# A change to a kernel

A Trainium2 kernel in Tile for eight cores. Each change is traced through the code before it is run; then its result is given, and at the end why.

## The inputs

From the reference program:

~~~python
kernel_name = 'mk_adaln_d1_jaxref_r4_8b40f5'
~~~

The reference program's inputs, by name, type and shape, before any split over the cores:

~~~text
L0_attn_x: bfloat16 [4, 1024, 256]
L0_attn_Wq: bfloat16 [256, 256]
L0_attn_bq: bfloat16 [256]
L0_attn_Wk: bfloat16 [256, 256]
L0_attn_bk: bfloat16 [256]
L0_attn_Wv: bfloat16 [256, 256]
L0_attn_bv: bfloat16 [256]
L0_ffn_gate_w: bfloat16 [256, 8]
L0_ffn_dense_1_w: bfloat16 [8, 1024, 256]
L0_ffn_dense_1_b: bfloat16 [8, 1024]
L0_ffn_dense_2_w: bfloat16 [8, 256, 512]
L0_ffn_dense_2_b: bfloat16 [8, 256]
L0_c: bfloat16 [4, 256]
L0_wmod: bfloat16 [256, 1536]
~~~

## The kernel

This version passes the check below. Lines that stand in the diff are not repeated here, as marked.

~~~python
import numpy as np
import ml_dtypes
from concourse import mybir
import concourse.bass as bass
from concourse.libnrt import ArmIdentity, PhysicalAddress, get_dma_mask_from_physical
BF = mybir.dt.bfloat16
F32 = mybir.dt.float32
F16 = mybir.dt.float16
U16 = mybir.dt.uint16
U32 = mybir.dt.uint32
I32 = mybir.dt.int32
A = mybir.ActivationFunctionType
OP = mybir.AluOpType
AX = mybir.AxisListType
C = 168
NS = 8 * C
GROUPS = [[0, 1, 2, 3, 4], [5, 6, 7]]
CORES = [list(range(8))]
def input_shard_spec():
    return {
        "L0_attn_x": (("core_a", "core_b"), "hbm", None),
        "L0_c": (("core_a", "core_b"), None),
        "L0_ffn_dense_1_w": ("core_a", ("core_b", "hbm"), None),
        "L0_ffn_dense_2_w": ("core_a", None, ("core_b", "hbm")),
    }
def _bf_consts():
    e = np.arange(256)
    f = np.arange(129)
    ang = 2 * np.pi * np.outer(e, f) / 256.0
    Fm = np.zeros((256, 260))
    Fm[:, 0:129] = np.cos(ang)
    Fm[:, 129] = np.cos(ang[:, 1])
    Fm[:, 130:259] = -np.sin(ang)
    Fm[:, 130] = 0.0
    Fm[:, 258] = 0.0
    Fm[:, 259] = -np.sin(ang[:, 1])
    d = np.arange(256)
    IA = 2 * np.cos(2 * np.pi * np.outer(np.arange(128), d) / 256.0)
    IA[0] = 1.0
    IB = -2 * np.sin(2 * np.pi * np.outer(np.arange(128), d) / 256.0)
    IB[0] = (-1.0) ** d
    IF = np.stack([IA, IB]) / 256.0
    p = np.arange(128)
    tri = (p[:, None] <= p[None, :]).astype(float)
    tris = (p[:, None] < p[None, :]).astype(float)
    io = np.tile(1.0 + np.repeat(np.arange(C), 8)[None, :], (128, 1))
    bf = ml_dtypes.bfloat16
    return (Fm.reshape(2, 128, 260).transpose(1, 0, 2).reshape(128, 520).astype(bf),
            np.concatenate([np.eye(128), tri, tris], axis=1).astype(bf),
            IF.transpose(1, 0, 2).reshape(128, 512).astype(bf), io.astype(bf))
def _h_consts():
    p = np.arange(128)
    b16 = (p[:, None] % 16 == p[None, :] % 16).astype(float)
    oj = (p[:, None] // 16 == np.arange(8)[None, :]).astype(float)
    return np.concatenate([b16, oj], axis=1).astype(np.float16)
def _f_consts():
    io8 = np.arange(8)
    ce = np.zeros((2, 8))
    inn = np.zeros((2, 8))
    zz = np.zeros((2, 8))
    for g, es in enumerate(GROUPS):
        for i, e in enumerate(es):
            ce[g, e] = i * C - len(es) * C
            inn[g, e] = 1.0
        zz[g] = len(es) * C
# ... lines 66 to 76 stand in the diff
    rank = arm.logical % 8
    dst = PhysicalAddress.from_phys(phys[0], node_id=arm.node_id_4)
    if rank == 0:
        return rank, dst, [bin(get_dma_mask_from_physical(phys[r], phys[0])).count("1") for r in range(1, 8)]
    return rank, dst, get_dma_mask_from_physical(phys[rank], phys[0])
def kernel(tc, ins, outs):
    nc = tc.nc
    x = ins["L0_attn_x"]
    with (
        tc.sbuf_pool(name="const", bufs=1) as cp,
        tc.sbuf_pool(name="work", bufs=2) as wp,
        tc.psum_pool(name="ps", bufs=1) as ps,
    ):
        def bank(shape, tag, dt=F32):
            n = int(np.prod(shape[1:]))
            t = ps.tile([128, 512 if dt == F32 else 1024], dt, name="bank%d" % tag, tag="bank%d" % tag)
            v = t[:shape[0], :n]
            if len(shape) == 3:
                v = v.rearrange("p (a b) -> p a b", a=shape[1])
            return v
        nc.scalar.preload_act_table_set("natural_log_exp_and_others")
        pid = nc.gpsimd.partition_id()
        c0, c1, c2, c3 = _bf_consts()
        xt = cp.tile([128, 4, 256], BF, name="xt")
        nc.sync.dma_start(out=xt[:], in_=x[0].rearrange("(t p) d -> p t d", p=128))
        cF = cp.tile([128, 520], BF, name="cF")
        nc.scalar.dma_start(out=cF[:], in_=nc.inline_tensor(c0, name="cFd")[:])
        wq = cp.tile([128, 3, 2, 256], BF, name="wq")
        rows = cp.tile([44, 256], BF, name="rows")
        for i, n in enumerate(["bq", "bk", "bv"]):
            nc.scalar.dma_start(out=rows[i:i + 1, :], in_=ins["L0_attn_" + n][None, :])
        nc.scalar.dma_start(out=rows[3:4, :], in_=ins["L0_c"][:, :])
        cb = cp.tile([128, 384], BF, name="cb")
        nc.sync.dma_start(out=cb[:], in_=nc.inline_tensor(c1, name="cbd")[:])
        for i, n in enumerate(["Wq", "Wk", "Wv"]):
            nc.sync.dma_start(out=wq[:, i], in_=ins["L0_attn_" + n][:, :].rearrange("(k p) d -> p k d", p=128))
        wm = cp.tile([128, 2, 1536], BF, name="wm")
        wmv = ins["L0_wmod"][:, :].rearrange("(k p) m -> p k m", p=128)
        nc.scalar.dma_start(out=wm[:, :, 0:512], in_=wmv[:, :, 0:512])
        nc.gpsimd.dma_start(out=rows[4:12, :], in_=ins["L0_ffn_dense_2_b"][:, :])
        nc.gpsimd.dma_start(out=rows[12:44, :], in_=ins["L0_ffn_dense_1_b"][:, :].rearrange("e (j c) -> (e j) c", c=256))
        w1 = cp.tile([128, 4, 2, 256], BF, name="w1")
        nc.scalar.dma_start(out=w1[:], in_=ins["L0_ffn_dense_1_w"][:, :, :].rearrange("e (f g) d -> f e g d", g=2))
        w2 = cp.tile([128, 4, 2, 128], BF, name="w2")
        nc.sync.dma_start(out=w2[:], in_=ins["L0_ffn_dense_2_w"][:, :, :].rearrange("e (t p) f -> p e t f", p=128))
        nc.sync.dma_start(out=wm[:, :, 512:1536], in_=wmv[:, :, 512:1536])
        IFt = cp.tile([128, 512], BF, name="IFt")
        nc.sync.dma_start(out=IFt[:], in_=nc.inline_tensor(c2, name="IFd")[:])
        iot = cp.tile([128, 8 * C], BF, name="iot")
        nc.sync.dma_start(out=iot[:], in_=nc.inline_tensor(c3, name="iotd")[:])
        gw = cp.tile([128, 2, 8], BF, name="gw")
        nc.gpsimd.dma_start(out=gw[:], in_=ins["L0_ffn_gate_w"][:, :].rearrange("(t p) e -> p t e", p=128))
        hc = cp.tile([128, 136], F16, name="hc")
# ... lines 130 to 138 stand in the diff
        tris = cb[:, 256:384]
        IFc = IFt[:].rearrange("p (k f) -> p k f", k=2)
        iota1 = iot[:].rearrange("p (c e) -> p c e", e=8)
        b16 = hc[:, 0:128]
        oj = hc[:, 128:136]
        io8 = fc[:, 0:8]
        ceg = fc[:, 8:24].rearrange("p (g e) -> p g e", g=2)
        ing = fc[:, 24:40].rearrange("p (g e) -> p g e", g=2)
# ... lines 147 to 152 stand in the diff
        nc.vector.memset(eps8[:], 1e-8)
        tiny = cp.tile([128, 1], F32, name="tiny")
        nc.vector.memset(tiny[:], 1e-19)
        st1 = cp.tile([128, 4, 6], F32, name="st1")
        mv1 = cp.tile([128, 4, 2], F32, name="mv1")
        for t in range(4):
            nc.vector.bn_stats(out=st1[:, t], in_=xt[:, t])
        for t in range(4):
            nc.vector.bn_aggr(out=mv1[:, t], in_=st1[:, t])
        def rstd_of(mv, n, nm):
            l = wp.tile([128, n], F32, name="lnv" + nm)
            r = cp.tile([128, n], F32, name="rstd" + nm)
            nc.scalar.activation(l[:], mv, A.Ln, bias=eps5[:])
            nc.scalar.activation(r[:], l[:], A.Exp, scale=-0.5)
            return r
        rp = bank([128, 24], 6, BF)
        for k in range(2):
            nc.tensor.transpose(rp[:, 12 * k:12 * k + 12], rows[0:12, 128 * k:128 * k + 128], ident[0:12, 0:12])
        rT = cp.tile([128, 2, 12], BF, name="rT")
        nc.vector.tensor_copy(out=rT[:], in_=rp.rearrange("p (k a) -> p k a", k=2))
        rp2 = bank([128, 2, 44], 7, BF)
        for g in range(2):
            nc.tensor.transpose(rp2[:, g], rows[0:44, g:256:2], ident[0:44, 0:44])
        b1c = cp.tile([128, 2, 32], F32, name="b1c")
        nc.vector.tensor_copy(out=b1c[:], in_=rp2[:, :, 12:44])
        b1v = cp.tile([128, 32], F32, name="b1v")
        nc.vector.tensor_scalar(out=b1v[:], in0=b1c[:, 1], scalar1=1.0, scalar2=None, op0=OP.add)
        sc = cp.tile([128, 2], BF, name="sc")
        scn = cp.tile([128, 2], F32, name="scn")
        sce = cp.tile([128, 2], F32, name="sce")
        nc.vector.tensor_scalar(out=scn[:], in0=rT[:, :, 3], scalar1=-1.0, scalar2=80.0, op0=OP.mult, op1=OP.min)
        nc.scalar.activation(sce[:], scn[:], A.Exp)
        nc.vector.tensor_scalar(out=sce[:], in0=sce[:], scalar1=1.0, scalar2=None, op0=OP.add)
        nc.vector.reciprocal(out=scn[:], in_=sce[:])
        nc.vector.tensor_tensor(out=sc[:], in0=scn[:], in1=rT[:, :, 3], op=OP.mult)
        rstd1 = rstd_of(mv1[:, :, 1], 4, "a")
        xn = cp.tile([128, 4, 256], BF, name="xn")
        for t in range(4):
            nc.vector.tensor_scalar(out=xn[:, t], in0=xt[:, t], scalar1=mv1[:, t, 0:1], scalar2=rstd1[:, t:t + 1],
                                    op0=OP.subtract, op1=OP.mult)
        Aw = cp.tile([128, 3, 2, 260], BF, name="Aw")
        for j in range(3):
            for dt in range(2):
                pa = bank([128, 260], (2 * j + dt) % 4)
                for k in range(2):
                    nc.tensor.matmul(pa, lhsT=wq[:, j, k, 128 * dt:128 * dt + 128], rhs=Fm[:, k], start=k == 0, stop=k == 1)
                if (j + dt) % 2:
                    nc.scalar.copy(Aw[:, j, dt], pa)
                else:
                    nc.vector.tensor_copy(out=Aw[:, j, dt], in_=pa)
        brow = cp.tile([1, 3, 260], BF, name="brow")
        for j in range(3):
            pb = bank([1, 260], 4 + j % 2)
            for k in range(2):
# ... lines 207 to 213 stand in the diff
                        nc.tensor.matmul(pmn[:, 2 * i + dt:2 * i + dt + 1],
                                         lhsT=wm[:, k, 256 * ch + 128 * dt:256 * ch + 128 * dt + 128],
                                         rhs=sc[:, k:k + 1], start=k == 0, stop=k == 1)
            m = cp.tile([128, len(chunks), 2], F32, name="mod" + nm)
            nc.vector.tensor_copy(out=m[:], in_=pmn.rearrange("p (a b) -> p a b", b=2))
            return m
        m1 = modcols([0, 1], "a")
        ca1 = cp.tile([128, 2], F32, name="ca1")
        nc.vector.tensor_scalar(out=ca1[:], in0=m1[:, 1], scalar1=1.0, scalar2=None, op0=OP.add)
        hT = cp.tile([128, 2, 512], BF, name="hT")
        pt = bank([128, 2, 512], 6, BF)
        for t in range(4):
            for dt in range(2):
# ... lines 227 to 238 stand in the diff
                if j == 2:
                    nc.vector.tensor_copy(out=z[:, j], in_=pz)
                else:
                    nc.scalar.copy(z[:, j], pz)
            sq = wp.tile([128, 3, 260], BF, name="sq")
            nc.vector.tensor_tensor(out=sq[:], in0=z[:], in1=z[:], op=OP.mult)
            m2 = wp.tile([128, 3, 130], BF, name="m2", bufs=4)
            nc.vector.tensor_tensor(out=m2[:], in0=sq[:, :, 0:130], in1=sq[:, :, 130:260], op=OP.add)
            lm = wp.tile([128, 3, 130], F32, name="lm", bufs=4)
            nc.scalar.activation(lm[:], m2[:], A.Ln, bias=tiny[:])
            nc.scalar.activation(lm[:], lm[:], A.Exp, scale=0.5)
            nc.scalar.activation(lm[:], lm[:], A.Ln, bias=eps8[:])
            nc.vector.tensor_tensor(out=lm[:, 1], in0=lm[:, 1], in1=lm[:, 2], op=OP.add)
            r = wp.tile([128, 2, 130], BF, name="r", bufs=4)
# ... lines 253 to 258 stand in the diff
            t2 = wp.tile([128, 2, 130], BF, name="t2", bufs=4)
            nc.vector.tensor_tensor(out=t1[:], in0=kn[:], in1=zz[:, 2, 0:1].broadcast_to([128, 2, 130]), op=OP.mult)
# ... lines 261 to 283 stand in the diff
                    nc.tensor.transpose(pw[:, o:o + 128], w1[:, i, g, 128 * dt:128 * dt + 128], ident)
            for t in range(2):
                nc.tensor.transpose(pw[:, 512 + 128 * t:640 + 128 * t], w2[:, i, t], ident)
            nc.vector.tensor_copy(out=wsend[:, i, 0:512], in_=pw[:, 0:512])
            nc.scalar.mul(wsend[:, i, 512:768], pw[:, 512:768], 1.0 / 1.702)
        for i in range(4):
            wtrans(i)
        def wgather(pieces):
            with tc.collective(replica_groups=CORES, shared_outs=[wr[:, i] for i in pieces], sems=len(pieces)) as cc:
                incs = [cc.remote_dma_broadcast_einops(wr[:, i], wsend[:, i], remote_sem=cc.sems[n], repeat="R p f -> S p R f")
                        for n, i in enumerate(pieces)]
# ... lines 295 to 322 stand in the diff
        mk = cp.tile([128, 4, 8], BF, name="mk")
        v8 = cp.tile([128, 4, 8], F32, name="v8")
# ... lines 325 to 394 stand in the diff
        ok = cp.tile([128, 4, 8], F32, name="ok")
        nc.gpsimd.tensor_scalar(out=ok[:], in0=pos[:], scalar1=float(C), scalar2=None, op0=OP.is_lt)
        s4 = [128, 4, 8]
        sl = cp.tile([128, 2, 2, 4], F32, name="sl")
        for g in range(2):
            va = cp.tile(s4, F32, name="va%d" % g)
            vb = cp.tile(s4, F32, name="vb%d" % g)
            nc.gpsimd.tensor_tensor(out=va[:], in0=pos[:], in1=ceg[:, g, None, :].broadcast_to(s4), op=OP.add)
            nc.gpsimd.tensor_tensor(out=vb[:], in0=ok[:], in1=ing[:, g, None, :].broadcast_to(s4), op=OP.mult)
            nc.gpsimd.tensor_tensor(out=va[:], in0=va[:], in1=vb[:], op=OP.mult)
            tm = cp.tile([128, 2, 4, 8], F32, name="tm%d" % g)
            for k in range(2):
                nc.gpsimd.tensor_tensor(out=tm[:, k], in0=va[:], in1=oh[:, k], op=OP.mult)
            nc.vector.tensor_reduce(out=sl[:, g], in_=tm[:], axis=AX.X, op=OP.add)
        slf = cp.tile([128, 2, 8], F32, name="slf")
        nc.gpsimd.tensor_tensor(out=slf[:], in0=sl[:].rearrange("p g k t -> p g (k t)"), in1=zg, op=OP.add)
# ... lines 411 to 421 stand in the diff
            nc.gpsimd.memset(y[:, len(es) * C:], 0.0)
            ys.append(y)
        b2g = cp.tile([128, 2, 8], F32, name="b2g")
        for k in range(2):
            nc.vector.tensor_scalar(out=b2g[:, k], in0=b2c[:, k], scalar1=gbc[:, k:k + 1], scalar2=None, op0=OP.mult)
        def disp(e0, e1):
            n = (e1 - e0) * C
            pd = [bank([128, n], 6 + q) for q in range(2)]
            for dt in range(2):
# ... lines 431 to 436 stand in the diff
        def up(e):
            i, a = e % 4, e // 4
            gsb = wp.tile([128, 4, C], BF, name="gsb", bufs=3)
            vsb = wp.tile([128, 4, C], BF, name="vsb", bufs=3)
            for jp in range(2):
                pg = bank([128, 2, C], 2 * jp)
                pv = bank([128, 2, C], 2 * jp + 1)
                for g, pb in ((0, pg), (1, pv)):
                    for jj in range(2):
                        j = 2 * jp + jj
                        for dt in range(2):
                            o = (dt * 2 + g) * 128
                            nc.tensor.matmul(pb[:, jj], lhsT=wr[:, i, 4 * a + j, o:o + 128], rhs=hg[:, dt, C * e:C * e + C], start=dt == 0, stop=dt == 1)
                for jj in range(2):
                    j = 2 * jp + jj
                    nc.scalar.activation(gsb[:, j], pg[:, jj], A.Identity, bias=b1c[:, 0, 4 * e + j:4 * e + j + 1])
                    nc.vector.tensor_scalar(out=vsb[:, j], in0=pv[:, jj], scalar1=b1v[:, 4 * e + j:4 * e + j + 1], scalar2=10.0,
                                            op0=OP.add, op1=OP.min)
            nc.vector.tensor_scalar(out=gsb[:], in0=gsb[:], scalar1=9.0, scalar2=None, op0=OP.min)
            ssb = wp.tile([128, 4, C], BF, name="ssb", bufs=3)
            nc.scalar.activation(ssb[:], gsb[:], A.Silu, scale=1.702)
            hh = wp.tile([128, 4, C], BF, name="hh", bufs=3)
            if e < 5:
                nc.vector.tensor_scalar(out=vsb[:], in0=vsb[:], scalar1=-8.0, scalar2=None, op0=OP.max)
                nc.gpsimd.tensor_tensor(out=hh[:], in0=vsb[:], in1=ssb[:], op=OP.mult)
            else:
                nc.vector.scalar_tensor_tensor(out=hh[:], in0=vsb[:], scalar=-8.0, in1=ssb[:], op0=OP.max, op1=OP.mult)
            hhs[e] = hh
        def down(e):
            i, a = e % 4, e // 4
            hh = hhs.pop(e)
            g = 0 if e in GROUPS[0] else 1
            o = GROUPS[g].index(e) * C
            py = bank([128, 2, C], 4 + e % 2)
            for dt in range(2):
                for j in range(4):
                    nc.tensor.matmul(py[:, dt], lhsT=wr[:, i, 4 * a + j, 512 + 128 * dt:640 + 128 * dt], rhs=hh[:, j], start=j == 0, stop=j == 3)
            nc.scalar.activation(ys[g][:, o:o + C, 0], py[:, 0], A.Identity, bias=b2g[:, 0, e:e + 1], scale=gbc[:, 0:1])
            nc.vector.tensor_scalar(out=ys[g][:, o:o + C, 1], in0=py[:, 1], scalar1=gbc[:, 1:2], scalar2=b2g[:, 1, e:e + 1], op0=OP.mult, op1=OP.add)
        gk = [[None, None], [None, None]]
        def gather(g):
            for k in range(2):
                gt = cp.tile([128, 512, 2], BF, name="gk%d%d" % (g, k))
# ... lines 480 to 497 stand in the diff
        for t in range(4):
            pk = bank([128, 2, 256], t)
            for k in range(2):
                for dt in range(2):
                    for g in range(2):
                        nc.tensor.matmul(pk[:, k, 128 * dt:128 * dt + 128], lhsT=gk[g][k][:, 128 * t:128 * t + 128, dt], rhs=ident,
                                         start=g == 0, stop=g == 1)
            nc.vector.scalar_tensor_tensor(out=x2[:, t], in0=pk[:, 0], scalar=wk[:, 0, t:t + 1], in1=x2[:, t], op0=OP.mult, op1=OP.add)
            nc.vector.scalar_tensor_tensor(out=ot[:, t], in0=pk[:, 1], scalar=wk[:, 1, t:t + 1], in1=x2[:, t], op0=OP.mult, op1=OP.add)
        og = cp.tile([128, 4, 8, 256], BF, name="og")
        ov = outs[0][:, :, :].rearrange("b (h t p) d -> p t (b h) d", p=128, t=4)
        with tc.collective(replica_groups=CORES, shared_outs=[og[:]], sems=4) as cc:
            for arm in tc.SwitchCoreId([mybir.EngineType.Pool, mybir.EngineType.SP], n=256):
                rank, dst, masks = _route(arm)
                if rank == 0:
                    cc.wait_entry_barrier(synchronizes=[og[:]])
                for t in range(4):
                    if rank == 0:
                        cc.wait_inc(cc.sems[t], sum(masks), acquire=[og[:, t]])
                        nc.sync.dma_start(out=ov[:, t, 0], in_=ot[:, t])
                        nc.sync.dma_start(out=ov[:, t, 1:8], in_=og[:, t, 1:8])
                    else:
                        cc.remote_dma(og[:, t, rank], ot[:, t], remote_sem=cc.sems[t], pid=dst.pnc, routing_id=dst.rid,
                                      dma_engine_mask=masks)
~~~

## The check

Each version is built for the chip and then run in the instruction-level simulator with its race detector on. The run must end, and the outputs must be finite and agree with the reference within bounds. A version can fail by a data race, a semaphore race, a deadlock, NaN or inf, wrong values, a read of memory that it has not written, or a refusal by the build. The simulator fills memory that was never written with NaN and refuses most reads of bytes that still belong to an earlier tile. Tile gives a tile its slot at its first write; tiles of one tag take their slots in the order in which the code first writes them, while other ready work may be reordered; a deadlock over slots is found when the kernel is built.

## Change 1, to the kernel above

~~~diff
--- before.py
+++ after.py
@@ -66,11 +66,14 @@
     row = np.concatenate([io8, ce.reshape(-1), inn.reshape(-1), zz.reshape(-1)])
     return np.tile(row[None, :], (128, 1)).astype(np.float32)
 def _pm_consts():
-    t = np.zeros((8, 8, 128))
-    for r in range(8):
-        if r % 2 == 1:
-            t[r, r - 1, :] = 1.0
-    return t.reshape(64, 128).astype(ml_dtypes.bfloat16)
+    t = np.zeros((8, 128, 8, 4))
+    first = np.arange(128) == 0
+    for r in range(1, 8, 2):
+        t[r, :, r - 1, 0] = 1.0
+        t[r, :, r - 1, 1] = 1.0
+        t[r, :, r - 1, 2] = first
+        t[r, :, r - 1, 3] = first - 1.0
+    return t.reshape(1024, 32).astype(np.float32)
 def _route(arm):
     base = int(arm) // 8 * 8
     phys = {ArmIdentity(base + j, n=256).logical % 8: (base + j) % 128 for j in range(8)}
@@ -130,9 +133,9 @@
         nc.gpsimd.dma_start(out=hc[:], in_=nc.inline_tensor(_h_consts(), name="hcd")[:])
         fc = cp.tile([128, 56], F32, name="fc")
         nc.gpsimd.dma_start(out=fc[:], in_=nc.inline_tensor(_f_consts(), name="fcd")[:])
-        pm = cp.tile([8, 128], BF, name="pm")
+        pm = cp.tile([128, 8, 4], F32, name="pm")
         pmd = nc.inline_tensor(_pm_consts(), name="pmd")
-        nc.gpsimd.dma_start(out=pm[:], in_=pmd[bass.ds(pid * 8, 8), :])
+        nc.gpsimd.dma_start(out=pm[:].rearrange("p r c -> p (r c)"), in_=pmd[bass.ds(pid * 128, 128), :])
         Fm = cF[:].rearrange("p (k f) -> p k f", k=2)
         ident = cb[:, 0:128]
         tri = cb[:, 128:256]
@@ -147,6 +150,13 @@
         zg = fc[:, 40:56].rearrange("p (g e) -> p g e", g=2)
         ones = cp.tile([128, 128], BF, name="ones")
         nc.vector.memset(ones[:], 1.0)
+        wide = cp.tile([128, 512], BF, name="wide")
+        nc.vector.memset(wide[:], 1.0)
+        def warm(n, dep=None):
+            pw = bank([128, 512], 7)
+            for _ in range(n):
+                nc.tensor.matmul(pw, lhsT=ones[:] if dep is None else dep, rhs=wide[:], start=True, stop=True)
+        warm(8)
         eps5 = cp.tile([128, 1], F32, name="eps5")
         nc.vector.memset(eps5[:], 1e-5)
         eps8 = cp.tile([128, 1], F32, name="eps8")
@@ -207,7 +217,7 @@
                 nc.tensor.matmul(pb, lhsT=rT[:, k, j:j + 1], rhs=Fm[:, k], start=k == 0, stop=k == 1)
             nc.scalar.copy(brow[:, j], pb)
         def modcols(chunks, nm):
-            pmn = bank([128, 2 * len(chunks)], 5)
+            pmn = bank([128, 2 * len(chunks)], 3)
             for i, ch in enumerate(chunks):
                 for dt in range(2):
                     for k in range(2):
@@ -227,12 +237,45 @@
                 nc.tensor.transpose(pt[:, dt, 128 * t:128 * t + 128], xn[:, t, 128 * dt:128 * dt + 128], ident)
         nc.vector.tensor_scalar(out=hT[:, 0], in0=pt[:, 0], scalar1=ca1[:, 0:1], scalar2=m1[:, 0, 0:1], op0=OP.mult, op1=OP.add)
         nc.scalar.activation(hT[:, 1], pt[:, 1], A.Identity, bias=m1[:, 0, 1:2], scale=ca1[:, 1:2])
+        m2c = modcols([3, 4, 5], "b")
+        cb1 = cp.tile([128, 2], F32, name="cb1")
+        nc.vector.tensor_scalar(out=cb1[:], in0=m2c[:, 1], scalar1=1.0, scalar2=None, op0=OP.add)
+        def gclamp(out, g, shape, nm):
+            s = cp.tile(shape, F32, name="gs" + nm)
+            a = cp.tile(shape, F32, name="ga" + nm)
+            nc.vector.tensor_scalar(out=s[:], in0=g, scalar1=0.0, scalar2=2.0, op0=OP.is_ge, op1=OP.mult)
+            nc.vector.scalar_tensor_tensor(out=a[:], in0=s[:], scalar=-1.0, in1=g, op0=OP.add, op1=OP.mult)
+            nc.vector.tensor_scalar(out=a[:], in0=a[:], scalar1=0.25, scalar2=None, op0=OP.max)
+            nc.vector.scalar_tensor_tensor(out=out, in0=s[:], scalar=-1.0, in1=a[:], op0=OP.add, op1=OP.mult)
+        gbc = cp.tile([128, 2], F32, name="gbc")
+        gclamp(gbc[:], m2c[:, 2], [128, 2], "b")
+        b2c = cp.tile([128, 2, 8], F32, name="b2c")
+        nc.vector.tensor_copy(out=b2c[:], in_=rT[:, :, 4:12])
+        pga = bank([128, 256], 2)
+        for k in range(2):
+            nc.tensor.matmul(pga, lhsT=sc[:, k:k + 1].broadcast_to([128, 128]), rhs=wm[:, k, 512:768], start=k == 0, stop=k == 1)
+        gar = cp.tile([128, 256], F32, name="gar")
+        gclamp(gar[:], pga, [128, 256], "a")
+        IFg = cp.tile([128, 2, 256], BF, name="IFg")
+        for k in range(2):
+            nc.vector.tensor_tensor(out=IFg[:, k], in0=IFc[:, k], in1=gar[:], op=OP.mult)
+        gwp = cp.tile([128, 2, 8], BF, name="gwp")
+        sbc = cp.tile([128, 2], BF, name="sbc")
+        nc.vector.tensor_copy(out=sbc[:], in_=m2c[:, 0])
+        pg0 = bank([1, 8], 3)
+        for k in range(2):
+            nc.vector.tensor_scalar(out=gwp[:, k], in0=gw[:, k], scalar1=cb1[:, k:k + 1], scalar2=None, op0=OP.mult)
+            nc.tensor.matmul(pg0, lhsT=sbc[:, k:k + 1], rhs=gw[:, k], start=k == 0, stop=k == 1)
+        g0 = cp.tile([1, 2, 8], BF, name="g0")
+        nc.vector.tensor_copy(out=g0[:, 0], in_=pg0)
+        nc.vector.tensor_tensor(out=g0[:, 1], in0=pg0, in1=g0[:, 0], op=OP.subtract)
         qh = cp.tile([128, 4, 2, 130], BF, name="qh")
+        YQs, pos_ = [], []
         X = cp.tile([128, 4, 2, 130], BF, name="X")
         for t in range(4):
             z = wp.tile([128, 3, 260], BF, name="z", bufs=4)
             for j in range(3):
-                pz = bank([128, 260], (3 * t + j) % 4)
+                pz = bank([128, 260], (3 * t + j) % 2)
                 for dt in range(2):
                     nc.tensor.matmul(pz, lhsT=hT[:, dt, 128 * t:128 * t + 128], rhs=Aw[:, j, dt], start=dt == 0, stop=False)
                 nc.tensor.matmul(pz, lhsT=ones[0:1, :], rhs=brow[0:1, j], start=False, stop=True)
@@ -253,6 +296,7 @@
             nc.scalar.activation(r[:], lm[:, 0:2], A.Exp, scale=-1.0)
             zz = z[:].rearrange("p j (h f) -> p j h f", h=2)
             nc.gpsimd.tensor_tensor(out=qh[:, t], in0=zz[:, 0], in1=r[:, 0:1].broadcast_to([128, 2, 130]), op=OP.mult)
+            nc.gpsimd.tensor_copy(out=qh[:, t, 1, 0:1], in_=qh[:, t, 0, 128:129])
             kn = wp.tile([128, 2, 130], BF, name="kn", bufs=4)
             nc.vector.tensor_tensor(out=kn[:], in0=zz[:, 1], in1=r[:, 1:2].broadcast_to([128, 2, 130]), op=OP.mult)
             t1 = wp.tile([128, 2, 130], BF, name="t1", bufs=4)
@@ -261,23 +305,49 @@
             nc.vector.tensor_tensor(out=t2[:], in0=kn[:], in1=zz[:, 2, 1:2].broadcast_to([128, 2, 130]), op=OP.mult)
             nc.vector.tensor_tensor(out=X[:, t, 0], in0=t1[:, 0], in1=t2[:, 1], op=OP.subtract)
             nc.vector.tensor_tensor(out=X[:, t, 1], in0=t1[:, 1], in1=t2[:, 0], op=OP.add)
+            S = bank([128, 260], 2)
+            nc.tensor.matmul(S, lhsT=tri, rhs=X[:, t].rearrange("p h f -> p (h f)"), start=True, stop=t == 0)
+            for tt in range(t):
+                nc.tensor.matmul(S, lhsT=ones[:], rhs=X[:, tt].rearrange("p h f -> p (h f)"), start=False, stop=tt == t - 1)
+            sb = wp.tile([128, 2, 130], BF, name="sb", bufs=4)
+            nc.scalar.copy(sb[:], S.rearrange("p (h f) -> p h f", h=2))
+            t3 = wp.tile([128, 2, 130], BF, name="t3", bufs=4)
+            t4 = wp.tile([128, 2, 130], BF, name="t4", bufs=4)
+            nc.vector.tensor_tensor(out=t3[:], in0=sb[:], in1=qh[:, t, 0:1].broadcast_to([128, 2, 130]), op=OP.mult)
+            nc.vector.tensor_tensor(out=t4[:], in0=sb[:], in1=qh[:, t, 1:2].broadcast_to([128, 2, 130]), op=OP.mult)
+            Y = wp.tile([128, 256], BF, name="Y", bufs=4)
+            nc.vector.tensor_tensor(out=Y[:, 0:129], in0=t3[:, 0, 0:129], in1=t4[:, 1, 0:129], op=OP.add)
+            nc.vector.tensor_tensor(out=Y[:, 129:256], in0=t3[:, 1, 1:128], in1=t4[:, 0, 1:128], op=OP.subtract)
+            pyq = bank([128, 4, 128], 3, BF)
+            for k in range(2):
+                nc.tensor.transpose(pyq[:, 2 + k], qh[:, t, k, 0:128], ident)
+            for k in range(2):
+                nc.tensor.transpose(pyq[:, k], Y[:, 128 * k:128 * k + 128], ident)
+            YQ = wp.tile([128, 4, 128], BF, name="YQ", bufs=4)
+            nc.vector.tensor_copy(out=YQ[:], in_=pyq)
+            YQs.append(YQ)
+            po = bank([128, 256], 4 + t)
+            nc.tensor.matmul(po, lhsT=ident, rhs=xt[:, t], start=True, stop=False)
+            for k in range(2):
+                nc.tensor.matmul(po, lhsT=YQ[:, k], rhs=IFg[:, k], start=False, stop=False)
+            pos_.append(po)
         Xf = X[:].rearrange("p t h f -> p t (h f)")
-        pe = bank([1, 260], 4)
-        for t in range(4):
-            nc.tensor.matmul(pe, lhsT=ones[:, 0:1], rhs=Xf[:, t], start=t == 0, stop=t == 3)
-        ex = cp.tile([1, 2, 260], BF, name="ex")
-        nc.vector.tensor_copy(out=ex[:, 0], in_=pe)
-        nc.vector.tensor_tensor(out=ex[:, 1], in0=pe, in1=ex[:, 0], op=OP.subtract)
-        exr = cp.tile([8, 520], BF, name="exr")
+        pe = bank([128, 4], 3)
+        for t in range(4):
+            for n, l in enumerate([X[:, t, 0, 0:128], X[:, t, 1, 0:128], X[:, t, 0, 128:129].broadcast_to([128, 128])]):
+                nc.tensor.matmul(pe[:, n:n + 1], lhsT=l, rhs=ones[:, 0:1], start=t == 0, stop=t == 3)
+        ex = cp.tile([128, 4], F32, name="ex")
+        nc.vector.tensor_copy(out=ex[:, 0:3], in_=pe[:, 0:3])
+        nc.vector.tensor_copy(out=ex[:, 3:4], in_=pe[:, 0:1])
+        exr = cp.tile([128, 8, 4], F32, name="exr")
         with tc.collective(replica_groups=CORES, shared_outs=[exr[:]], sems=1) as cc:
             (recv,) = cc.sems
-            inc = cc.remote_dma_broadcast_einops(exr[:], ex[:].rearrange("p a f -> p (a f)"), remote_sem=recv,
-                                                 repeat="R p f -> S (R p) f")
+            inc = cc.remote_dma_broadcast_einops(exr[:], ex[:], remote_sem=recv, repeat="R p f -> S p R f")
             cc.wait_inc(recv, inc, acquire=[exr[:]])
         wsend = cp.tile([128, 4, 768], BF, name="wsend")
         wr = cp.tile([128, 4, 8, 768], BF, name="wr")
         def wtrans(i):
-            pw = bank([128, 768], 6 + i % 2, BF)
+            pw = bank([128, 768], i % 2, BF)
             for dt in range(2):
                 for g in range(2):
                     o = (dt * 2 + g) * 128
@@ -295,28 +365,17 @@
                 for n, i in enumerate(pieces):
                     cc.wait_inc(cc.sems[n], incs[n], acquire=[wr[:, i]])
         wgather([0, 1, 2, 3])
-        m2c = modcols([3, 4, 5], "b")
-        cb1 = cp.tile([128, 2], F32, name="cb1")
-        nc.vector.tensor_scalar(out=cb1[:], in0=m2c[:, 1], scalar1=1.0, scalar2=None, op0=OP.add)
-        def gclamp(out, g, shape, nm):
-            s = cp.tile(shape, F32, name="gs" + nm)
-            a = cp.tile(shape, F32, name="ga" + nm)
-            nc.vector.tensor_scalar(out=s[:], in0=g, scalar1=0.0, scalar2=2.0, op0=OP.is_ge, op1=OP.mult)
-            nc.vector.scalar_tensor_tensor(out=a[:], in0=s[:], scalar=-1.0, in1=g, op0=OP.add, op1=OP.mult)
-            nc.vector.tensor_scalar(out=a[:], in0=a[:], scalar1=0.25, scalar2=None, op0=OP.max)
-            nc.vector.scalar_tensor_tensor(out=out, in0=s[:], scalar=-1.0, in1=a[:], op0=OP.add, op1=OP.mult)
-        gbc = cp.tile([128, 2], F32, name="gbc")
-        gclamp(gbc[:], m2c[:, 2], [128, 2], "b")
-        b2c = cp.tile([128, 2, 8], F32, name="b2c")
-        nc.vector.tensor_copy(out=b2c[:], in_=rT[:, :, 4:12])
-        pga = bank([128, 256], 5)
+        pr = cp.tile([128, 8, 4], F32, name="pr")
+        nc.vector.tensor_tensor(out=pr[:], in0=exr[:], in1=pm[:], op=OP.mult)
+        P = cp.tile([128, 4], F32, name="P")
+        nc.vector.tensor_reduce(out=P[:], in_=pr[:].rearrange("p r c -> p c r"), axis=AX.X, op=OP.add)
+        nc.vector.tensor_tensor(out=P[:, 2:3], in0=P[:, 2:3], in1=P[:, 3:4], op=OP.add)
+        G = cp.tile([128, 2, 256], BF, name="G")
+        Gt = cp.tile([128, 2, 256], F32, name="Gt")
         for k in range(2):
-            nc.tensor.matmul(pga, lhsT=sc[:, k:k + 1].broadcast_to([128, 128]), rhs=wm[:, k, 512:768], start=k == 0, stop=k == 1)
-        gar = cp.tile([128, 256], F32, name="gar")
-        gclamp(gar[:], pga, [128, 256], "a")
-        IFg = cp.tile([128, 2, 256], BF, name="IFg")
-        for k in range(2):
-            nc.vector.tensor_tensor(out=IFg[:, k], in0=IFc[:, k], in1=gar[:], op=OP.mult)
+            nc.scalar.activation(Gt[:, k], IFg[:, 1], A.Identity, scale=P[:, 1 + k:2 + k])
+            nc.vector.scalar_tensor_tensor(out=G[:, k], in0=IFg[:, 0], scalar=P[:, k:k + 1], in1=Gt[:, k], op0=OP.mult, op1=OP.add)
+        hg = cp.tile([128, 2, NS], BF, name="hg")
         x2 = cp.tile([128, 4, 256], F32, name="x2")
         xn2 = cp.tile([128, 4, 256], BF, name="xn2")
         oh = cp.tile([128, 2, 4, 8], F32, name="oh")
@@ -325,70 +384,49 @@
         i8 = cp.tile([128, 4, 8], U32, name="i8")
         pos = cp.tile([128, 4, 8], F32, name="pos")
         D = cp.tile([128, 4, C, 8], BF, name="D")
-        for t in range(4):
-            S = bank([128, 260], t % 2)
-            nc.tensor.matmul(S, lhsT=tri, rhs=Xf[:, t], start=True, stop=False)
-            for tt in range(t):
-                nc.tensor.matmul(S, lhsT=ones[:], rhs=Xf[:, tt], start=False, stop=False)
-            nc.tensor.matmul(S, lhsT=pm[:], rhs=exr[:, 0:260], start=False, stop=False)
-            nc.tensor.matmul(S, lhsT=pm[:], rhs=exr[:, 260:520], start=False, stop=True)
-            sb = wp.tile([128, 2, 130], BF, name="sb", bufs=4)
-            nc.scalar.copy(sb[:], S.rearrange("p (h f) -> p h f", h=2))
-            t1 = wp.tile([128, 2, 130], BF, name="t1", bufs=4)
-            t2 = wp.tile([128, 2, 130], BF, name="t2", bufs=4)
-            nc.vector.tensor_tensor(out=t1[:], in0=sb[:], in1=qh[:, t, 0:1].broadcast_to([128, 2, 130]), op=OP.mult)
-            nc.vector.tensor_tensor(out=t2[:], in0=sb[:], in1=qh[:, t, 1:2].broadcast_to([128, 2, 130]), op=OP.mult)
-            Y = wp.tile([128, 2, 130], BF, name="Y", bufs=4)
-            nc.vector.tensor_tensor(out=Y[:, 0], in0=t1[:, 0], in1=t2[:, 1], op=OP.add)
-            nc.vector.tensor_tensor(out=Y[:, 1], in0=t1[:, 1], in1=t2[:, 0], op=OP.subtract)
-            nc.vector.tensor_copy(out=Y[:, 1, 0:1], in_=Y[:, 0, 128:129])
-            py = bank([128, 2, 128], 4, BF)
-            for k in range(2):
-                nc.tensor.transpose(py[:, k], Y[:, k, 0:128], ident)
-            YT = wp.tile([128, 2, 128], BF, name="YT", bufs=4)
-            nc.scalar.copy(YT[:], py)
-            po = bank([128, 256], 2 + t % 2)
-            nc.tensor.matmul(po, lhsT=ident, rhs=xt[:, t], start=True, stop=False)
-            for k in range(2):
-                nc.tensor.matmul(po, lhsT=YT[:, k], rhs=IFg[:, k], start=False, stop=k == 1)
+        pd0 = bank([128, 2, C], 0)
+        for t in range(4):
+            po = pos_[t]
+            for k in range(2):
+                nc.tensor.matmul(po, lhsT=YQs[t][:, 2 + k], rhs=G[:, k], start=False, stop=k == 1)
             st2 = wp.tile([128, 6], F32, name="st2", bufs=4)
             nc.vector.bn_stats(out=st2[:], in_=po)
             mv2 = wp.tile([128, 2], F32, name="mv2", bufs=4)
             nc.vector.bn_aggr(out=mv2[:], in_=st2[:])
-            nc.scalar.copy(x2[:, t], po)
             r2 = rstd_of(mv2[:, 1:2], 1, "b%d" % t)
             nc.vector.tensor_scalar(out=xn2[:, t], in0=po, scalar1=mv2[:, 0:1], scalar2=r2[:], op0=OP.subtract, op1=OP.mult)
-            ph = bank([128, 2, 128], 5, BF)
+            ph = bank([128, 2, 128], 3, BF)
             for k in range(2):
                 nc.tensor.transpose(ph[:, k], xn2[:, t, 128 * k:128 * k + 128], ident)
-            h2T = wp.tile([128, 2, 128], BF, name="h2T", bufs=4)
-            nc.vector.tensor_scalar(out=h2T[:, 0], in0=ph[:, 0], scalar1=cb1[:, 0:1], scalar2=m2c[:, 0, 0:1], op0=OP.mult, op1=OP.add)
-            nc.scalar.activation(h2T[:, 1], ph[:, 1], A.Identity, bias=m2c[:, 0, 1:2], scale=cb1[:, 1:2])
-            pg = bank([128, 8], 6)
-            for k in range(2):
-                nc.tensor.matmul(pg, lhsT=h2T[:, k], rhs=gw[:, k], start=k == 0, stop=k == 1)
-            gts = wp.tile([128, 8], F32, name="gts", bufs=4)
-            nc.vector.tensor_copy(out=gts[:], in_=pg)
-            nc.vector.max_with_indices(out_max=v8[:, t], out_indices=i8[:, t], in_=gts[:])
-            idf = wp.tile([128, 2], F32, name="idf", bufs=4)
-            nc.vector.tensor_copy(out=idf[:], in_=i8[:, t, 0:2])
-            for k in range(2):
-                nc.vector.tensor_scalar(out=oh[:, k, t], in0=io8, scalar1=idf[:, k:k + 1], scalar2=None, op0=OP.is_equal)
+            xT = wp.tile([128, 2, 128], BF, name="xT", bufs=4)
+            nc.scalar.copy(xT[:], ph)
+            nc.scalar.copy(x2[:, t], po)
+            pg = bank([128, 8], 2)
+            for k in range(2):
+                nc.tensor.matmul(pg, lhsT=xT[:, k], rhs=gwp[:, k], start=k == 0, stop=False)
+            for k in range(2):
+                nc.tensor.matmul(pg, lhsT=ones[0:1, :], rhs=g0[:, k], start=False, stop=k == 1)
+            nc.vector.max_with_indices(out_max=v8[:, t], out_indices=i8[:, t], in_=pg)
+            nc.vector.tensor_tensor(out=oh[:, :, t], in0=io8[:, None, :].broadcast_to([128, 2, 8]),
+                                    in1=i8[:, t, 0:2, None].broadcast_to([128, 2, 8]), op=OP.is_equal)
             nc.vector.tensor_tensor(out=mk[:, t], in0=oh[:, 0, t], in1=oh[:, 1, t], op=OP.add)
-            pp = bank([128, 8], 7)
+            pp = bank([128, 8], 1)
             nc.tensor.matmul(pp, lhsT=tris, rhs=mk[:, t], start=True, stop=t == 0)
             for tt in range(t):
                 nc.tensor.matmul(pp, lhsT=ones[:], rhs=mk[:, tt], start=False, stop=tt == t - 1)
             pq = wp.tile([128, 8], BF, name="pq", bufs=4)
             nc.vector.scalar_tensor_tensor(out=pq[:], in0=pp, scalar=1.0, in1=mk[:, t], op0=OP.add, op1=OP.mult)
             nc.scalar.copy(pos[:, t], pp)
-            nc.vector.tensor_tensor(out=D[:, t], in0=iota1,
-                                    in1=pq[:, None, :].broadcast_to([128, C, 8]), op=OP.is_equal)
+            nc.vector.tensor_tensor(out=D[:, t], in0=iota1, in1=pq[:, None, :].broadcast_to([128, C, 8]), op=OP.is_equal)
+            for dt in range(2):
+                nc.tensor.matmul(pd0[:, dt], lhsT=xn2[:, t, 128 * dt:128 * dt + 128], rhs=D[:, t, :, 0], start=t == 0, stop=t == 3)
         wk = cp.tile([128, 2, 4], F32, name="wk")
         dv = cp.tile([128, 4], F32, name="dv")
         nc.vector.tensor_tensor(out=dv[:], in0=v8[:, :, 1], in1=v8[:, :, 0], op=OP.subtract)
         ed = cp.tile([128, 4], F32, name="ed")
         nc.scalar.activation(ed[:], dv[:], A.Exp)
+        dum = cp.tile([128, 1], F32, name="dum")
+        nc.scalar.activation(dum[:], ed[:, 0:1], A.Silu)
         nc.vector.tensor_scalar(out=dv[:], in0=ed[:], scalar1=1.0, scalar2=None, op0=OP.add)
         nc.vector.reciprocal(out=wk[:, 0], in_=dv[:])
         nc.vector.tensor_tensor(out=wk[:, 1], in0=wk[:, 0], in1=ed[:], op=OP.mult)
@@ -411,11 +449,10 @@
         W = cp.tile([128, 16, 8], F16, name="W")
         nc.gpsimd.tensor_tensor(out=W[:], in0=oj[:, None, :].broadcast_to([128, 16, 8]),
                                 in1=slf[:].rearrange("p g a -> p (g a)")[:, :, None].broadcast_to([128, 16, 8]), op=OP.mult)
-        pc = bank([128, 128], 4)
+        pc = bank([128, 128], 5)
         nc.tensor.matmul(pc, lhsT=b16, rhs=W[:].rearrange("p a b -> p (a b)"), start=True, stop=True)
         idC = cp.tile([128, 2, 2, 32], U16, name="idC")
         nc.vector.tensor_scalar(out=idC[:], in0=pc.rearrange("p (g k a) -> p g k a", g=2, k=2), scalar1=2.0, scalar2=None, op0=OP.mult)
-        hg = cp.tile([128, 2, NS], BF, name="hg")
         ys = []
         for g, es in enumerate(GROUPS):
             y = cp.tile([128, len(es) * C + 8, 2], BF, name="y%d" % g)
@@ -431,6 +468,8 @@
                 for t in range(4):
                     nc.tensor.matmul(pd[dt], lhsT=xn2[:, t, 128 * dt:128 * dt + 128], rhs=D[:, t, :, e0:e1].transpose([0, 2, 1]),
                                      start=t == 0, stop=t == 3)
+            emit(e0, e1, pd)
+        def emit(e0, e1, pd):
             nc.vector.tensor_scalar(out=hg[:, 0, C * e0:C * e1], in0=pd[0], scalar1=cb1[:, 0:1], scalar2=m2c[:, 0, 0:1], op0=OP.mult, op1=OP.add)
             nc.scalar.activation(hg[:, 1, C * e0:C * e1], pd[1], A.Identity, bias=m2c[:, 0, 1:2], scale=cb1[:, 1:2])
         hhs = {}
@@ -480,18 +519,20 @@
                 nc.gpsimd.indirect_copy(gt[:], ys[g][:], idC[:, g, k], i_know_this_is_slow=True)
                 gk[g][k] = gt
         with tc.manual_schedule(engines={mybir.EngineType.PE}):
-            disp(0, 1)
+            emit(0, 1, [pd0[:, 0], pd0[:, 1]])
+            disp(1, 4)
             up(0)
-            disp(1, 4)
-            for e in range(1, 8):
-                up(e)
+            up(1)
+            for e in range(2, 8):
                 if e == 2:
                     disp(4, 7)
                 if e == 5:
                     disp(7, 8)
-                down(e - 1)
-                if e - 1 == GROUPS[0][-1]:
+                up(e)
+                down(e - 2)
+                if e - 2 == GROUPS[0][-1]:
                     gather(0)
+            down(6)
             down(7)
             gather(1)
         ot = cp.tile([128, 4, 256], BF, name="ot")
~~~

### Trace

1. Hunks, in order.
 - `_pm_consts`: table becomes (8,128,8,4) reshaped to (1024,32) F32.
 - `pm`: tile [128,8,4] F32, loaded from rows `pid*128`.
 - `wide`, `warm(8)`: eight matmuls into bank 7.
 - `modcols`: bank 5 becomes bank 3.
 - `m2c`, `gclamp`, `gbc`, `b2c`, `pga` (bank 2), `IFg` move up; `gwp`, `sbc`, `pg0` (bank 3), `g0` are new.
 - First t loop: `pz` on banks 0 and 1; `S` (bank 2), `t3`, `t4`, `Y`, `pyq` (bank 3), `YQ`, and `po` on bank 4+t left open.
 - `qh[:, t, 1, 0:1]` overwritten by GpSimd.
 - `pe` [128,4] in bank 3 with three columns; `ex`, `exr` and the broadcast reshaped; `wtrans` on banks 0 and 1.
 - `pr`, `P`, `G`, `Gt`; `hg` allocated earlier.
 - Second t loop: `po` closed, `ph` bank 3, `xT`, `pg` bank 2, `pp` bank 1, `pd0` bank 0.
 - `dum`; `pc` on bank 5; `emit` split out of `disp`; PE order with `down(e - 2)`.

2. `pm`: row `pid*128+p` holds 8×4 floats, and 8·128 = 1024 rows match `ds(pid * 128, 128)`. Core 3 gets ones at source 2, columns 0 and 1; column 2 is one only at p=0, and column 3 is 0 at p=0 and -1 elsewhere. Even cores get zeros. Shapes agree.

3. `warm(8)`: `ones` and `wide` are both memset first. Each matmul has N=512 F32 = 2048 bytes, one bank, with `start=True`. Nobody reads it, and `rp2` takes bank 7 next. Harmless.

4. Moved names: does anything read before its writer? `m2c` needs `wm[:, :, 512:1536]`, `rT` and `sc`, all earlier. `gw`, `IFc`, `cb1` and `gar` precede `IFg` and `gwp`. `hg` is first written in `emit`. Each name has its writer ahead of its reader. `gwp` is BF against BF `xT`; `g0` is [1,2,8] against `ones[0:1, :]`, K=1 on both sides.

5. Algebra of the split prefix. The old output is q_re·(P_re·IA + P_im·IB) + q_im·(P_im·IA − P_re·IB). `G[:,0]` = IFg0·P0 + IFg1·P1, and `G[:,1]` = IFg0·P1 + IFg1·P2 with P2 = −P_re for p>0. At p=0, P2 is bin 128, and `qh[:, t, 1, 0:1]` carries q_re[128]. Does that overwrite spoil `t4`? At bin 0, `t4[:,1,0]` = sb_im[0]·q, and `Fm[:,130] = 0` makes sb_im[0] zero. `Y[:, 129:256]` starts at bin 1, and `Y[:,128]` is bin 128, feeding row 0 of IB. Closed.

6. `po` held open in banks 4 to 7. In bank 4+t the order is the ident matmul with start, two `YQ[:, k]` without, then two with `G`, stop at k=1. Between them come `pe` (3), `wtrans` (0, 1) and later `pc` (5), first written after every `po`. `disp` reaches banks 6 and 7 later. No second start enters those banks. `YQ` has bufs=4 for four trips, all live: enough.

7. `pe`: the question is whether three column groups may be open at once in bank 3.
 `nc.tensor.matmul(pe[:, n:n + 1], lhsT=l, rhs=ones[:, 0:1], start=t == 0, stop=t == 3)` sits with n inside t. All outputs cover 128 partitions of one bank.
 The Trainium skill (PSUM) says a `first_mm` matmul clears the written bits of the whole 2 KiB bank over the quadrants it writes, leaving data, and a later matmul without it overwrites where the bit is clear.
 - t=0, n=0: column 0 gets tile 0's sum, bit set.
 - t=0, n=1: start clears the bank; only column 1's bit is set.
 - t=0, n=2: start clears again; only column 2's bit is set.
 - t=1, n=0: no start, bit 0 clear, so tile 1's sum overwrites tile 0's.
 - t=1, n=1: column 1 is overwritten likewise.
 - t=1, n=2: bit set, adds.
 - t=2 and t=3: all add.
 Columns 0 and 1 hold tiles 1 to 3; only column 2 holds all four. No bank-wide zeroing seeds this group. `ex[:, 3:4]` copies column 0, short as well.

8. Who uses it: `ex` is broadcast, and odd cores take source r−1, so P0, P1 and P2 (p>0) lack 128 of 512 tokens of prefix. All bytes are finite and written.

9. `pd0 = bank([128, 2, C], 0)`: 2·168·4 = 1344 bytes, one bank. `nc.tensor.matmul(pd0[:, dt], ..., start=t == 0, stop=t == 3)` again has dt inside t.
 - t=0, dt=0 starts; t=0, dt=1 starts and clears column group 0's bits.
 - t=1, dt=0 overwrites; dt=1 adds.
 - t=3 ends with dt=0 holding tiles 1 to 3.
 Each slot of expert 0 receives one token through D, so slots whose token lies in tile 0 read zero for the first 128 features, on every core. `emit(0, 1, ...)` writes that to `hg`. `disp` keeps dt outside t and uses two banks, so it lacks the problem. `py` and `pk` finish each inner group before the next start.

10. Collective: `repeat="R p f -> S p R f"` puts each core's [128,4] into `exr[:, R]`; `wait_inc(recv, inc, acquire=[exr[:]])` precedes `pr`. All eight blocks arrive, so no NaN from unwritten slots multiplied by zero.

11. `max_with_indices(..., in_=pg)` has one PSUM input on VectorE. `is_equal` takes F32 `io8` and U32 indices: small integers, exact. `scalar_tensor_tensor` on `pp` has one PSUM input. The new GpSimd copy touches only `qh` in SBUF.

12. PE order: `up(e)` then `down(e - 2)` keeps `hh` of e, e−1 and e−2 live, three slots with bufs=3; `up(e+1)` follows `down(e - 2)`. `emit(0,1)` drains bank 0 before `up(0)` needs it. For `disp(1, 4)` banks 6 and 7 are drained by the readers of `po`, for the later ones by the previous emit. No cycle appears. `gather(0)` follows `down(4)`, after the whole group.

13. Forecast: the build and ordering should hold. Two interleaved accumulation groups lose their first tile: `pe` on what odd cores receive, `pd0` for expert 0 everywhere. Both follow from issue order and stay finite, giving wrong values. The remaining doubt is whether the simulator's written-bits clear bank-wide as the chip's do.

Verdict before the run: it gives wrong values (chance of passing: 17 in 100).

### Result

The version was refused by the build.

~~~text
ValueError: Not enough space for pool "work" with 57.75 kb per partition, max_allocated=0 in MemoryType.SB. There was 52.09375 kb per partition left
Pool allocated at kernel.py:106
~~~

## Trying a fix

The message says that pool "work" wants 57.75 kb per partition where 52.09375 kb were left. With rows padded to 32 bytes, its printed tiles sum to 59136 bytes, exactly 57.75 kb; 53344 bytes were left, so 5792 are missing. The change set this off: `t3` and `t4` add 4352 bytes, `YQ` 4096 and `xT` 2048, more than the dropped `YT` and `h2T` return. The const pool also gained `wide`, `G` and `Gt`. A repair must free 5792 bytes. `YQ` needs its four slots, but `m2`, `lm`, `t3` and `t4` die within their own trip, so two slots each suffice and free 1600 + 3136 + 2176 = 6912 bytes. The refused build also hid the interleaved groups of steps 7 and 9. There only the bank's first matmul may carry `start`, so `pe` and `pd0` are mended too.

~~~diff
--- before.py
+++ after.py
@@ -286,7 +286,7 @@
             sq = wp.tile([128, 3, 260], BF, name="sq")
             nc.vector.tensor_tensor(out=sq[:], in0=z[:], in1=z[:], op=OP.mult)
-            m2 = wp.tile([128, 3, 130], BF, name="m2", bufs=4)
+            m2 = wp.tile([128, 3, 130], BF, name="m2", bufs=2)
             nc.vector.tensor_tensor(out=m2[:], in0=sq[:, :, 0:130], in1=sq[:, :, 130:260], op=OP.add)
-            lm = wp.tile([128, 3, 130], F32, name="lm", bufs=4)
+            lm = wp.tile([128, 3, 130], F32, name="lm", bufs=2)
             nc.scalar.activation(lm[:], m2[:], A.Ln, bias=tiny[:])
             nc.scalar.activation(lm[:], lm[:], A.Exp, scale=0.5)
@@ -312,6 +312,6 @@
             sb = wp.tile([128, 2, 130], BF, name="sb", bufs=4)
             nc.scalar.copy(sb[:], S.rearrange("p (h f) -> p h f", h=2))
-            t3 = wp.tile([128, 2, 130], BF, name="t3", bufs=4)
-            t4 = wp.tile([128, 2, 130], BF, name="t4", bufs=4)
+            t3 = wp.tile([128, 2, 130], BF, name="t3", bufs=2)
+            t4 = wp.tile([128, 2, 130], BF, name="t4", bufs=2)
             nc.vector.tensor_tensor(out=t3[:], in0=sb[:], in1=qh[:, t, 0:1].broadcast_to([128, 2, 130]), op=OP.mult)
             nc.vector.tensor_tensor(out=t4[:], in0=sb[:], in1=qh[:, t, 1:2].broadcast_to([128, 2, 130]), op=OP.mult)
@@ -336,5 +336,5 @@
         for t in range(4):
             for n, l in enumerate([X[:, t, 0, 0:128], X[:, t, 1, 0:128], X[:, t, 0, 128:129].broadcast_to([128, 128])]):
-                nc.tensor.matmul(pe[:, n:n + 1], lhsT=l, rhs=ones[:, 0:1], start=t == 0, stop=t == 3)
+                nc.tensor.matmul(pe[:, n:n + 1], lhsT=l, rhs=ones[:, 0:1], start=t == 0 and n == 0, stop=t == 3)
         ex = cp.tile([128, 4], F32, name="ex")
         nc.vector.tensor_copy(out=ex[:, 0:3], in_=pe[:, 0:3])
@@ -420,5 +420,5 @@
             nc.vector.tensor_tensor(out=D[:, t], in0=iota1, in1=pq[:, None, :].broadcast_to([128, C, 8]), op=OP.is_equal)
             for dt in range(2):
-                nc.tensor.matmul(pd0[:, dt], lhsT=xn2[:, t, 128 * dt:128 * dt + 128], rhs=D[:, t, :, 0], start=t == 0, stop=t == 3)
+                nc.tensor.matmul(pd0[:, dt], lhsT=xn2[:, t, 128 * dt:128 * dt + 128], rhs=D[:, t, :, 0], start=t == 0 and dt == 0, stop=t == 3)
         wk = cp.tile([128, 2, 4], F32, name="wk")
         dv = cp.tile([128, 4], F32, name="dv")
~~~

The pool falls to 52224 bytes, 51.0 kb, which leaves 1120 bytes. A trip's use of the four tiles depends on no later trip, so two slots cannot close a cycle. In `pe` and `pd0` the one start clears the bank's bits, each other column's first matmul overwrites, and later ones add. This rests on TensorE keeping the code's order at t=0. Faults in the left-out lines or in tolerance remain possible. Chance of passing: 72 in 100.

The patched version stopped with an error in the simulator.

~~~text
concourse.bass_interp.WorkerFailure: Worker process crashed during simulation: 1 (exit code 1), 2 (exit code 1), 3 (exit code 1), 4 (exit code 1), 5 (exit code 1), 6 (exit code 1), 7 (exit code 1), 8 (exit code 1)
Worker 1 raised RuntimeError: I-568: start=False matmul into bank3_557 outside an open accumulation group in that PSUM bank (none started, already stopped, or the data belongs to another group): missing start=True?
(The other workers' errors are in this exception's `raised`, and on stderr.)
~~~

### A second try, on top of the first

The space fault is gone: the version was built and simulated. The first try's flags for `pe` fell short, and `pd0` has the same shape. The message names `bank3_557` and a `start=False` matmul there outside an open group. In `pe`, n=0 at t=0 alone starts, while every column still has `stop=t == 3`. So n=0 at t=3 stops, and n=1 follows in the same bank with `start=False` after that stop; n=1 at t=0 may already count as another group's data. The message prints no column to tell these apart. A repair can let each column's group run from start to stop alone in its bank. For `pe` the column loop goes outside. For `pd0` the work must stay within the t loop, so dt=1 gets bank 4, whose `po` is read out in trip 0 before it.

~~~diff
--- before.py
+++ after.py
@@ -334,7 +334,8 @@
         Xf = X[:].rearrange("p t h f -> p t (h f)")
         pe = bank([128, 4], 3)
-        for t in range(4):
-            for n, l in enumerate([X[:, t, 0, 0:128], X[:, t, 1, 0:128], X[:, t, 0, 128:129].broadcast_to([128, 128])]):
-                nc.tensor.matmul(pe[:, n:n + 1], lhsT=l, rhs=ones[:, 0:1], start=t == 0 and n == 0, stop=t == 3)
+        for n in range(3):
+            for t in range(4):
+                l = [X[:, t, 0, 0:128], X[:, t, 1, 0:128], X[:, t, 0, 128:129].broadcast_to([128, 128])][n]
+                nc.tensor.matmul(pe[:, n:n + 1], lhsT=l, rhs=ones[:, 0:1], start=t == 0, stop=t == 3)
         ex = cp.tile([128, 4], F32, name="ex")
         nc.vector.tensor_copy(out=ex[:, 0:3], in_=pe[:, 0:3])
@@ -385,5 +386,5 @@
         pos = cp.tile([128, 4, 8], F32, name="pos")
         D = cp.tile([128, 4, C, 8], BF, name="D")
-        pd0 = bank([128, 2, C], 0)
+        pd0 = [bank([128, C], 4 * dt) for dt in range(2)]
         for t in range(4):
             po = pos_[t]
@@ -420,5 +421,5 @@
             nc.vector.tensor_tensor(out=D[:, t], in0=iota1, in1=pq[:, None, :].broadcast_to([128, C, 8]), op=OP.is_equal)
             for dt in range(2):
-                nc.tensor.matmul(pd0[:, dt], lhsT=xn2[:, t, 128 * dt:128 * dt + 128], rhs=D[:, t, :, 0], start=t == 0 and dt == 0, stop=t == 3)
+                nc.tensor.matmul(pd0[dt], lhsT=xn2[:, t, 128 * dt:128 * dt + 128], rhs=D[:, t, :, 0], start=t == 0, stop=t == 3)
         wk = cp.tile([128, 2, 4], F32, name="wk")
         dv = cp.tile([128, 4], F32, name="dv")
@@ -520,5 +521,5 @@
                 gk[g][k] = gt
         with tc.manual_schedule(engines={mybir.EngineType.PE}):
-            emit(0, 1, [pd0[:, 0], pd0[:, 1]])
+            emit(0, 1, pd0)
             disp(1, 4)
             up(0)
~~~

Each `pe` column now starts, adds four tiles and stops before the next start, which clears bits but leaves data. `pd0` has one group per bank. Bank 4 waits for `po` of trip 0, whose readers depend on none of this, and its next user, `py` of `down(0)`, comes after `emit`. The new risk is slot order in bank 4. Values behind the stopped point are still unseen. Chance of passing: 77 in 100.

The patched version passed the check.

The pass shows that the freed bytes fit and that one group at a time per bank satisfies the simulator; nothing was run on a chip. The patch cures the fault, giving up two slots each of `m2`, `lm`, `t3` and `t4`, and bank 4 for `pd0`. "must stay within the t loop" is false: a `dt` loop after it would also do.

## Why change 1 failed

The deciding rule is the capacity limit, counted as Tile's rules have it: a tag costs its padded tile times `bufs`. Before the change the work pool took 53120 bytes, and the const pool 2304 less than after it. That left a margin of 2528 bytes, which protected the passing kernel. The change asked for 6016 more in the work pool and 2304 in the const pool, 8320 in all.

The interleaved groups were a second matter. By the Trainium skill (PSUM) a `first_mm` matmul clears the written bits of its whole bank over the quadrants it writes, so a sibling column's next matmul overwrites its partial sum. In this kernel the simulator also demands that a `start=False` matmul fall inside a group open in its bank. One start shared by three columns that each carry their own stop breaks that demand, although on the chip `last_mm` has no observable effect. Groups that run one after another in a bank, or in separate banks, satisfy both rules.

On a chip. The build refuses this version, so no program exists and nothing reaches a chip.

The trace in hindsight. No step added up SBUF. Step 1 listed `t3`, `t4`, `YQ`, `G`, `Gt` and `wide` without a byte. Step 6 wrote "`YQ` has bufs=4 for four trips, all live: enough", asking whether slots suffice, never whether they fit. Step 13's "the build and ordering should hold" rested on that gap, and the verdict of wrong values named a result that the build never let the version reach.

The printed shapes pointed to it. Const tiles come to about 159488 bytes after the change; with 59136 that is 218624, above the roughly 208 KiB (212992) that the Trainium skill (SBUF) gives as usable. The passing kernel's total, about 210304, was already within 3 KiB of it.

Steps 7 and 9 hold as reasoning about the written bits, but no run tested the repeated `start` as the change wrote it. The first try ran with a single start per bank and met the simulator's rule on open groups instead. In the patched version each group runs alone in its bank until it stops, so its pass does not measure the wrong values that the trace foretold.

To carry over. When a change adds tiles or slots beside a nearly full SBUF, sum every tag's padded bytes times `bufs` over all pools and compare with the usable partition size before studying values. Then check that of the accumulation groups that share a bank and a quadrant, each stops before another starts there.
